# Projection-weight loading and splitting moved off the critical path: qkv_w in chunks, out_w through its own buffer during attention, pad memsets before the ropes, and interleaved gate/up matmuls

A Trainium2 kernel in raw Bass, reviewed for correctness before it was run.

## The reference

~~~python
import numpy as np
import jax
import jax.numpy as jnp
def _softmax(x, axis=-1):
    return jax.nn.softmax(x, axis=axis)
def _gelu(x):
    return jax.nn.gelu(x, approximate=True)
def _silu(x):
    return jax.nn.silu(x)
def _sigmoid(x):
    return jax.nn.sigmoid(x)
def _layernorm(x, axis=-1, eps=1e-05):
    m = jnp.mean(x, axis=axis, keepdims=True)
    v = jnp.var(x, axis=axis, keepdims=True)
    return (x - m) / jnp.sqrt(v + eps)
def _scatter_add(tgt, idx, src, axis=0):
    return tgt.at[idx].add(src)
def _segment_sum(src, seg, n):
    return jax.ops.segment_sum(src, seg, n)
kernel_name = 'mk_macaron_d1_jaxref_r8_913695'
def setup_inputs(seed: int=0):
    np.random.seed(seed)
    _w = jnp.asarray
    def _L0_attn_setup():
        import jax, jax.numpy as jnp
        import numpy as np
        B, S, E, H = (2, 256, 512, 32)
        D = E // H
        ROPE_BASE = 10000.0
        MASK_VAL = -66504.0
        def _rope(x, cos, sin):
            x1, x2 = jnp.split(x, 2, axis=-1)
            return jnp.concatenate([x1 * cos - x2 * sin, x2 * cos + x1 * sin], axis=-1)
        key = jax.random.key(seed)
        k1, k2, k3, k4, k5 = jax.random.split(key, 5)
        return {'hidden_states': jax.random.normal(k1, (B, S, E), dtype=jnp.float32), 'qkv_w': jax.random.normal(k2, (E, 3 * E), dtype=jnp.float32) * 0.02, 'qkv_b': jax.random.normal(k3, (3 * E,), dtype=jnp.float32) * 0.02, 'out_w': jax.random.normal(k4, (E, E), dtype=jnp.float32) * 0.02, 'out_b': jax.random.normal(k5, (E,), dtype=jnp.float32) * 0.02}
    _L0_attn_in = _L0_attn_setup()
    def _L0_ffn_setup():
        import jax, jax.numpy as jnp
        import numpy as np
        BLOCK = 64
        NF4_CODE = jnp.array([-1.0, -0.6961928009986877, -0.5250730514526367, -0.39491748809814453, -0.28444138169288635, -0.18477343022823334, -0.09105003625154495, 0.0, 0.07958029955625534, 0.16093020141124725, 0.24611230194568634, 0.33791524171829224, 0.44070982933044434, 0.5626170039176941, 0.7229568362236023, 1.0], dtype=jnp.float32)
        def dequant_nf4(q, absmax, shape):
            w = NF4_CODE[q.reshape(-1)]
            w = w.reshape(-1, BLOCK) * absmax[:, None]
            return w.reshape(shape)
        key = jax.random.key(seed)
        ks = jax.random.split(key, 7)
        HD, M = (512, 1792)
        nblk = HD * M // BLOCK
        x = jax.random.normal(ks[0], (2, 256, HD), dtype=jnp.float32)
        gate_q = jax.random.randint(ks[1], (M, HD), 0, 16, dtype=jnp.int32)
        up_q = jax.random.randint(ks[2], (M, HD), 0, 16, dtype=jnp.int32)
        down_q = jax.random.randint(ks[3], (HD, M), 0, 16, dtype=jnp.int32)
        gate_absmax = jax.random.uniform(ks[4], (nblk,), dtype=jnp.float32) * 0.05
        up_absmax = jax.random.uniform(ks[5], (nblk,), dtype=jnp.float32) * 0.05
        down_absmax = jax.random.uniform(ks[6], (nblk,), dtype=jnp.float32) * 0.05
        return {'x': x, 'gate_q': gate_q, 'gate_absmax': gate_absmax, 'up_q': up_q, 'up_absmax': up_absmax, 'down_q': down_q, 'down_absmax': down_absmax}
    _L0_ffn_in = _L0_ffn_setup()
    _d = {'L0_attn_hidden_states': _L0_attn_in['hidden_states'], 'L0_attn_qkv_w': _L0_attn_in['qkv_w'], 'L0_attn_qkv_b': _L0_attn_in['qkv_b'], 'L0_attn_out_w': _L0_attn_in['out_w'], 'L0_attn_out_b': _L0_attn_in['out_b'], 'L0_ffn_gate_q': _L0_ffn_in['gate_q'], 'L0_ffn_gate_absmax': _L0_ffn_in['gate_absmax'], 'L0_ffn_up_q': _L0_ffn_in['up_q'], 'L0_ffn_up_absmax': _L0_ffn_in['up_absmax'], 'L0_ffn_down_q': _L0_ffn_in['down_q'], 'L0_ffn_down_absmax': _L0_ffn_in['down_absmax']}
    _x0 = _d['L0_attn_hidden_states']
    _d['L0_attn_hidden_states'] = jax.random.normal(jax.random.fold_in(jax.random.key(seed), 1), (1, 1024, 512), dtype=_x0.dtype)
    del _x0
    return _d
def reference(L0_attn_hidden_states, L0_attn_qkv_w, L0_attn_qkv_b, L0_attn_out_w, L0_attn_out_b, L0_ffn_gate_q, L0_ffn_gate_absmax, L0_ffn_up_q, L0_ffn_up_absmax, L0_ffn_down_q, L0_ffn_down_absmax):
    def _L0_attn_ref(hidden_states, qkv_w, qkv_b, out_w, out_b):
        import jax, jax.numpy as jnp
        import numpy as np
        B, S, E, H = (2, 256, 512, 32)
        D = E // H
        ROPE_BASE = 10000.0
        MASK_VAL = -66504.0
        def _rope(x, cos, sin):
            x1, x2 = jnp.split(x, 2, axis=-1)
            return jnp.concatenate([x1 * cos - x2 * sin, x2 * cos + x1 * sin], axis=-1)
        b, s, e = hidden_states.shape
        qkv = hidden_states @ qkv_w + qkv_b
        q, k, v = jnp.split(qkv, 3, axis=-1)
        q = q.reshape(b, s, H, D)
        k = k.reshape(b, s, H, D)
        v = v.reshape(b, s, H, D)
        half = D // 2
        inv_freq = 1.0 / ROPE_BASE ** (jnp.arange(0, half, dtype=jnp.float32) / half)
        ang = jnp.arange(s, dtype=jnp.float32)[:, None] * inv_freq[None, :]
        cos = jnp.cos(ang)[None, :, None, :]
        sin = jnp.sin(ang)[None, :, None, :]
        q = _rope(q, cos, sin)
        k = _rope(k, cos, sin)
        scale = 1.0 / jnp.sqrt(jnp.asarray(D, dtype=hidden_states.dtype))
        scores = jnp.einsum('bqhd,bkhd->bhqk', q, k) * scale
        causal = jnp.tril(jnp.ones((s, s), dtype=scores.dtype))
        scores = scores + (1.0 - causal) * MASK_VAL
        probs = jax.nn.softmax(scores, axis=-1)
        ctx = jnp.einsum('bhqk,bkhd->bqhd', probs, v).reshape(b, s, e)
        return ctx @ out_w + out_b
    def _L0_ffn_ref(x, gate_q, gate_absmax, up_q, up_absmax, down_q, down_absmax):
        import jax, jax.numpy as jnp
        import numpy as np
        BLOCK = 64
        NF4_CODE = jnp.array([-1.0, -0.6961928009986877, -0.5250730514526367, -0.39491748809814453, -0.28444138169288635, -0.18477343022823334, -0.09105003625154495, 0.0, 0.07958029955625534, 0.16093020141124725, 0.24611230194568634, 0.33791524171829224, 0.44070982933044434, 0.5626170039176941, 0.7229568362236023, 1.0], dtype=jnp.float32)
        def dequant_nf4(q, absmax, shape):
            w = NF4_CODE[q.reshape(-1)]
            w = w.reshape(-1, BLOCK) * absmax[:, None]
            return w.reshape(shape)
        HD = x.shape[-1]
        M = gate_q.shape[0]
        Wg = dequant_nf4(gate_q, gate_absmax, (M, HD))
        Wu = dequant_nf4(up_q, up_absmax, (M, HD))
        Wd = dequant_nf4(down_q, down_absmax, (HD, M))
        g = jnp.einsum('bsh,mh->bsm', x, Wg)
        u = jnp.einsum('bsh,mh->bsm', x, Wu)
        h = jax.nn.silu(g) * u
        return jnp.einsum('bsm,hm->bsh', h, Wd)
    x = L0_attn_hidden_states
    x = x + 0.5 * _L0_ffn_ref(_layernorm(x, axis=-1), L0_ffn_gate_q, L0_ffn_gate_absmax, L0_ffn_up_q, L0_ffn_up_absmax, L0_ffn_down_q, L0_ffn_down_absmax)
    x = x + _L0_attn_ref(_layernorm(x, axis=-1), L0_attn_qkv_w, L0_attn_qkv_b, L0_attn_out_w, L0_attn_out_b)
    x = x + 0.5 * _L0_ffn_ref(_layernorm(x, axis=-1), L0_ffn_gate_q, L0_ffn_gate_absmax, L0_ffn_up_q, L0_ffn_up_absmax, L0_ffn_down_q, L0_ffn_down_absmax)
    return x
_drawn_inputs = setup_inputs
def setup_inputs(seed=0):
    import zlib
    import numpy as np
    out = dict(_drawn_inputs(seed))
    spreads = {}
    factors = {'L0_attn_qkv_w': 3.388,
     'L0_attn_qkv_b': 6.299,
     'L0_attn_out_w': 2.967,
     'L0_attn_out_b': 2.888,
     'L0_ffn_gate_absmax': 3.003,
     'L0_ffn_up_absmax': 3.021,
     'L0_ffn_down_absmax': 3.028}
    for name, (base, spread) in spreads.items():
        noise = np.random.default_rng([zlib.crc32(name.encode()), seed]).standard_normal(out[name].shape)
        drawn = base * np.exp(spread * noise) if base else spread * noise
        out[name] = jnp.asarray(drawn.astype(out[name].dtype))
    for name, factor in factors.items():
        out[name] = (out[name] * factor).astype(out[name].dtype)
    return out
~~~

## The kernel before

This version passed the check below.

Parts that the change does not touch are left out, as marked.

~~~python
from contextlib import ExitStack
import concourse.bass as bass
from concourse import mybir
from concourse.alu_op_type import AluOpType as ALU
ACT = mybir.ActivationFunctionType
AX = mybir.AxisListType
F32 = mybir.dt.float32
F32R = mybir.dt.float32r
BF16 = mybir.dt.bfloat16
I32 = mybir.dt.int32
P = 128
BANK = 512
HALF = 512
NF4_BLOCK = 64
HEADS = 32
EPS = 1e-5
MASKED = -66560.0 * 4
CREDIT = 2
NF4_LINES = {
    "n01": (0.30380716919898987, 1.1266502141952515),
    "n23": (0.1301555633544922, 0.12570475041866302),
    "n45": (0.09966795146465302, 0.014562468975782394),
# ... lines 23 to 28 left out
LINE_ORDER = ["p1011", "p1213", "n23", "n45", "p1415", "n01", "p89"]
LINE_SLOT = {name: n for n, name in enumerate(LINE_ORDER)}
LINES = len(LINE_ORDER)
MERGES = 6
def macaron_block(nc, x, qkv_w, qkv_b, out_w, out_b, gate_q, gate_absmax, up_q, up_absmax,
                  down_q, down_absmax, rope_cos, rope_sin, identity, out):
    S, E = x.shape[1], x.shape[2]
    M = gate_q.shape[0]
    ST = S // P
    HT = ST // 2
    KT = E // P
    MT = M // P
    DU = MT // 2
    UNITS = MT + DU
    CALL_UNITS = MT + 2 * DU
    D = E // HEADS
    GH = 4
    GROUPS = HEADS // GH
    GW = GH * D
    SLOT = 64
    KA = 3 * D
    SPACER = 1536
    KB = KA + 2
    with ExitStack() as top:
        def sem(name):
            return top.enter_context(nc.semaphore(name))
        def sb(ctx, name, shape, dt):
            return ctx.enter_context(nc.sbuf_tensor(name, shape, dt))
        xres = sb(top, "xres", [P, ST, E], F32)
        ident = sb(top, "ident", [P, P], F32)
        causal_mask = sb(top, "causal_mask", [P, P], BF16)
        ident_bf16 = sb(top, "ident_bf16", [P, P], BF16)
        cos_t = sb(top, "cos_t", [P, ST, D], F32)
        sin_t = sb(top, "sin_t", [P, ST, D], F32)
# ... lines 63 to 92 left out
        with ExitStack() as attn_mem:
            stack_q = sb(attn_mem, "stack_q", [P, ST, GH, SLOT], F32)
            stack_k = sb(attn_mem, "stack_k", [P, ST, GH, SLOT], F32)
            qT = sb(attn_mem, "qT", [P, 2, S], F32R)
            qTm = [sb(attn_mem, f"qTm{n}", [P, 2, S], F32R) for n in range(2)]
            kT = [sb(attn_mem, f"kT{n}", [P, 2, S], F32R) for n in range(2)]
            probs = [[sb(attn_mem, f"probs{a}{b}", [P, 2, HALF], F32) for b in range(2)] for a in range(2)]
            v_ext = [sb(attn_mem, f"v_ext{n}", [P, ST, GH, 32], F32) for n in range(2)]
            ctxT = sb(attn_mem, "ctxT", [P, HALF], F32)
            maxima = sb(attn_mem, "maxima", [P, 2, ST, GH], F32)
            row_max = sb(attn_mem, "row_max", [P, ST, GH], F32)
            inv_den = sb(attn_mem, "inv_den", [P, 2, HT, GH], F32)
            sb(attn_mem, "spacer", [P, SPACER], F32)
            q_nat = sb(attn_mem, "q_nat", [P, ST, E], F32)
            k_nat = sb(attn_mem, "k_nat", [P, ST, E], F32)
            v_nat = sb(attn_mem, "v_nat", [P, ST, E], F32)
            ctx_nat = sb(attn_mem, "ctx_nat", [P, ST, E], F32)
            wo = [sb(attn_mem, f"wo_{part}", [P, KT, E], F32R) for part in ("hi", "lo")]
        ps = top.enter_context(nc.psum_tensor("ps", [P, 8, BANK], F32))
        scratch = nc.dram_tensor("weights_split", (UNITS, P, 2, 1024), F32, kind="Internal").ap()
        x_loaded = [sem(f"x_loaded{n}") for n in range(2)]
        first_loaded = sem("first_loaded")
        consts_loaded = sem("consts_loaded")
        codes_loaded = [sem(f"codes_loaded{n}") for n in range(2)]
        t_ready = sem("t_ready")
# ... lines 118 to 135 left out
        const_set = sem("const_set")
        maxima_set = sem("maxima_set")
        waits_passed = sem("waits_passed")
        norm_stats = sem("norm_stats")
        norm_moments = sem("norm_moments")
        rstd_step = sem("rstd_step")
        rstd_ready = sem("rstd_ready")
        xn_ready = sem("xn_ready")
        xn_turned = sem("xn_turned")
        xT_hi_ready = sem("xT_hi_ready")
        xT_ready = sem("xT_ready")
        stored = sem("stored")
        raw_loaded = [sem("wqkv_loaded"), sem("wo_loaded")]
        raw_hi = sem("raw_hi")
        raw_split = sem("raw_split")
        xs_used = sem("xs_used")
        qkv_taken = sem("qkv_taken")
        qk_biased = sem("qk_biased")
        k_rope = sem("k_rope")
        q_rope = sem("q_rope")
        pads_set = sem("pads_set")
        stack_hi = sem("stack_hi")
        q_stacked = sem("q_stacked")
        k_stacked = sem("k_stacked")
        v_staged = sem("v_staged")
# ... lines 161 to 176 left out
        PV_STEPS = [(half, kt) for half in range(2) for kt in range((half + 1) * HT)]
        NPV = len(PV_STEPS)
        DIAG = [kt * P >= half * HALF for half, kt in PV_STEPS]
        NDIAG = sum(DIAG)
        def first_col(half, kt):
            return max(0, kt * P - half * HALF)
        MAX_TILES = []
# ... lines 184 to 189 left out
        NMAX = len(MAX_TILES)
        NMAX_LOW = len([tile for tile in MAX_TILES if tile[0] < HT])
        TURNS = [(operand, pair, half) for half in range(2) for operand in "kq" for pair in range(2)]
        TURNS += [("m", pair, half) for half in range(2) for pair in range(2)]
        SIDE_KINDS = ("turn", "max", "turn_ctx")
        SIDE_BANK, SIDE_BANKS, PV_BANK = 5, 3, 4
        TAIL, TAIL_STEPS = 8, 2
        SIDE_STEP = 3
        STEP_COLUMNS = 43
# ... lines 199 to 255 left out
        LEAD_PLAN, FIRST_PLAN = group_plan(False, False, True), group_plan(False, True, True)
        BODY_PLAN, LAST_PLAN = group_plan(True, True, True), group_plan(True, True, False)
        END_PLAN = [("pv", NPV - 1, -1), ("take_ctx", 1, -1), ("turn_ctx", 1, -1)]
# ... lines 259 to 283 left out
        FIRST_CONSTS, CONSTS = 3, 5
        def wait_unit_free(eng, call, n):
            if isinstance(n, int) and n >= MT + 2:
                eng.wait_ge(down_used, 2 * DU * call + n - MT - 1)
            elif isinstance(n, int) and n < 2 and call > 0:
                eng.wait_ge(down_used, 2 * DU * call + n - 1)
            else:
                eng.wait_ge(up_done, 2 * MT * call + 2 * n + 2)
# ... lines 292 to 294 left out
        def rope(eng, nat, biased, swapped, st, ready, steps):
# ... lines 296 to 303 left out
            wait_apart(eng, steps, 3 * st + 3)
            eng.tensor_tensor(dst, dst, tmp, ALU.add).then_inc(steps, 1)
        def take_turn(eng, n, u, bank):
            operand, pair, half = TURNS[n]
            dst = {"k": kT[u], "q": qT, "m": qTm[u]}[operand][:, pair, half * HALF:(half + 1) * HALF]
            if side_engine("turn", n) == "act":
                eng.activation(dst, ps[:, bank, :], ACT.Copy).then_inc(side_taken["act"], 1)
            else:
                eng.tensor_copy(dst, ps[:, bank, :]).then_inc(side_taken["dve"], 1)
        block = top.enter_context(nc.Block())
        @block.sync
        def _(sp):
# ... lines 316 to 336 left out
            load_gate_up(0, 0, 1)
            sp.dma_start(xres[:, 0:HT, :], x_dram[:, 0:HT, :]).then_inc(x_loaded[0], 16)
            sp.dma_start(xres[:, HT:ST, :], x_dram[:, HT:ST, :]).then_inc(x_loaded[1], 16)
            sp.dma_start(ident[:, :], identity).then_inc(first_loaded, 16)
            sp.dma_start(absmax_gu[:, 0], gate_absmax.rearrange("(t p b) -> p t b", p=P, t=MT)).then_inc(first_loaded, 16)
# ... lines 342 to 346 left out
            sp.dma_start(qkv_bias[:, :], qkv_b.rearrange("(a n) -> a n", a=1).broadcast_to([P, 3 * E])).then_inc(consts_loaded, 16)
            sp.dma_start(out_bias[:, :], out_b.rearrange("(a n) -> a n", a=1).broadcast_to([P, E])).then_inc(consts_loaded, 16)
            with sp.Fori(0, MT // 2 - 1) as i:
                for u in range(2):
                    s = 2 * i + u
                    sp.wait_ge(t_ready, s + 1)
                    load_gate_up(s + 2, u, i + 2)
                    spill(s, u)
            for s in range(MT - 2, UNITS):
                if s + 2 < UNITS:
                    sp.wait_ge(t_ready, s + 1)
                    load_down(s + 2 - MT, s % 2)
                spill(s, s % 2)
            for p in range(DU):
                v = MT + p
                sp.wait_ge(spilled[v % 2], 16 + 16 * (v // 2 + 1))
                reload(v, 0, UNITS + p, (UNITS + p) % 2)
                if p == 0:
                    sp.wait_ge(summed, UNITS + 1)
                    sp.dma_start(raw_w[:, :, :], qkv_w.rearrange("(c p) n -> p c n", p=P)).then_inc(raw_loaded[0], 16)
            sp.wait_ge(raw_split, KT)
            sp.dma_start(raw_w[:, :, 0:E], out_w.rearrange("(c p) n -> p c n", p=P)).then_inc(raw_loaded[1], 16)
            sp.wait_ge(projected, 1 + CREDIT)
            for n in range(2):
                reload(n, 1, n, n)
            with sp.Fori(0, MT // 2 - 1) as i:
                for u in range(2):
                    reload(2 * i + u + 2, 1, 2 * i + u + 2, u)
            for p in range(DU):
                reload(MT + p, 1, MT + p, (MT + p) % 2)
            for p in range(DU):
                reload(MT + p, 1, UNITS + p, (UNITS + p) % 2)
            sp.wait_ge(x_updated, ST + HT)
            sp.dma_start(out_dram[:, HT:ST, :], xres[:, HT:ST, :]).then_inc(stored, 16)
            for t in reversed(range(HT)):
                sp.wait_ge(x_updated, 2 * ST - t)
                sp.dma_start(out_dram[:, t, :], xres[:, t, :]).then_inc(stored, 16)
            sp.wait_ge(stored, 16 * (HT + 1))
        @block.gpsimd
        def _(pool):
            def shift_codes(s, u, k):
                wait_apart(pool, codes_loaded[u], 32 * k)
                pool.tensor_scalar(t_code[:, u, :], codes[u][:, :], 1.0, -7.0, ALU.mult, ALU.add).then_inc(t_ready, 1)
            def scale_unit(s, absmax, shape):
                pool.wait_ge(merged, MERGES * (s + 2))
                pool.wait_ge(w_turned, s + 1)
                pool.tensor_tensor(w_scaled[:, :], lines[:, LINE_SLOT["n01"], :], lines[:, LINE_SLOT["p89"], :],
                                   ALU.add).then_inc(summed, 1)
                pool.wait_ge(summed, s + 2)
                wv = w_scaled[:, :].rearrange("p (a b n) -> p a b n", a=shape[0], b=shape[1])
# ... lines 397 to 430 left out
            pool.tensor_copy(ident_bf16[:, :], ident[:, :]).then_inc(const_set, 1)
            with pool.Fori(0, MT // 2 - 1) as i:
                for u in range(2):
                    scale_gate_up(2 * i + u)
                    shift_codes(2 * i + u + 2, u, i + 2)
            pool.wait_ge(consts_loaded, 16 * CONSTS)
            for s in range(MT - 2, UNITS):
                (scale_gate_up if s < MT else scale_down)(s)
                if s + 2 < UNITS:
                    shift_codes(s + 2, s % 2, (s + 2) // 2 + 1)
            for half in range(2):
                inverse_deviation(half, ST)
            pool.sem_inc(q_rope, 1)
            with pool.Fori(0, ST) as st:
                rope(pool, q_nat, q_biased, q_swapped, st, (qk_biased, 2 * st + 1), q_rope)
            pool.wait_ge(xn_ready, 2 * ST)
            pool.wait_ge(xs_used, ST + CREDIT)
            pool.wait_ge(k_rope, 3 * ST + 1)
            pool.wait_ge(q_rope, 3 * ST + 1)
            pool.wait_ge(raw_split, KT + 1)
            pool.memset(stack_k[:, :, :, KA:KB], 1.0).then_inc(pads_set, 1)
            pool.memset(stack_k[:, :, :, KB:SLOT], 0.0).then_inc(pads_set, 1)
            pool.memset(stack_q[:, :, :, KA:SLOT], 0.0).then_inc(pads_set, 1)
            for n in range(2):
                pool.memset(v_ext[n][:, :, :, D:D + 1], 1.0).then_inc(pads_set, 1)
                pool.memset(v_ext[n][:, :, :, D + 1:32], 0.0).then_inc(pads_set, 1)
            def attend(plan, g, u):
                for kind, n, rel in plan:
                    if kind == "stack":
                        qg = q_nat[:, :, bass.ds((g + 1) * GW, GW)].rearrange("p t (j d) -> p t j d", j=GH)
                        wait_apart(pool, stack_hi, 2 * (g + 1) + 2)
                        pool.tensor_tensor(stack_q[:, :, :, D:2 * D], qg, stack_q[:, :, :, 0:D], ALU.subtract
                                           ).then_inc(q_stacked, 1)
                        pool.tensor_scalar(stack_q[:, :, :, 2 * D:3 * D], stack_q[:, :, :, 0:D], 1.0, 0.0, ALU.mult,
                                           ALU.add).then_inc(q_stacked, 1)
                    if kind == "pv" and plan is FIRST_PLAN and n < ST:
                        pool.tensor_tensor(xres[:, n, :], xres[:, n, :], out_bias[:, :], ALU.add).then_inc(bias_added, 1)
                    if kind == "score" and DIAG[n // 2]:
                        half, kt = PV_STEPS[n // 2]
                        c = first_col(half, kt)
                        tile = probs[n // 2 % 2][n % 2][:, :, c:c + P]
                        wait_apart(pool, exp_done, 2 * NPV * g + n + 1 + CREDIT)
                        pool.affine_select(out=tile, in_=tile, compare_op=ALU.is_ge, fill=0.0, base=0,
                                           pattern=[[0, 2], [1, P]], channel_multiplier=-1).then_inc(diag_masked, 1)
            run_groups(pool, attend)
            pool.wait_ge(consts_loaded, 16 * CONSTS)
            for half in range(2):
                inverse_deviation(half, 2 * ST)
        @block.scalar
        def _(act):
            def line(name, s, u, src):
                a, b = NF4_LINES[name]
                act.activation(lines[:, LINE_SLOT[name], :], src[:, u, :], ACT.Copy, bias=b, scale=a).then_inc(lines_ready, 1)
            def lines_first(s, u):
                act.wait_ge(t_ready, s + 1)
# ... lines 486 to 505 left out
            def silu(call, mt, half):
                n = 2 * MT * call + 2 * mt + half
                act.wait_ge(gate_done, n + 1)
                act.wait_ge(hid_done, n + 1)
                act.activation(silu_g[:, half, :], ps[:, 2 * half, :], ACT.Silu).then_inc(silu_done, 1)
            def hs_hi(call, n, u, half, p):
                if n >= MT + 2:
                    act.wait_ge(down_used, 2 * DU * call + n - MT - 1)
                act.activation(hs[u][:, 0, :, :], hid[:, bass.ds(2 * p, 2), half * HALF:(half + 1) * HALF], ACT.Copy
                               ).then_inc(hs_hi_ready, 1)
            def norm_hi(n, st):
                act.wait_ge(xn_turned, n + 1)
                act.activation(xT_hi[:, :, st * P:(st + 1) * P], ps[:, 6 + n % 2, :].rearrange("p (k s) -> p k s", k=KT),
                               ACT.Copy).then_inc(xT_hi_ready, 1)
            act.sem_inc(exp_done, CREDIT)
            act.sem_inc(ctxT_taken, 1)
# ... lines 522 to 543 left out
            for s in range(MT - 1, UNITS):
# ... lines 545 to 549 left out
                    silu(0, s - 1, 0)
                if s + 2 < UNITS:
                    lines_last(s + 2, u)
                if s <= MT:
                    silu(0, s - 1, 1)
                if s == MT:
                    act.wait_ge(hid_done, 2 * MT + CREDIT)
                if s >= MT:
                    hs_hi(0, s, u, 0, s - MT)
            for p in range(DU):
                v = UNITS + p
                hs_hi(0, v, v % 2, 1, p)
                if 2 <= p < 2 + KT:
                    c = p - 2
                    act.wait_ge(raw_loaded[0], 16)
                    act.activation(wqkv[0][:, c, :], raw_w[:, c, :], ACT.Copy).then_inc(raw_hi, 1)
            with act.Fori(0, ST // 2) as i:
                for u in range(2):
                    st = 2 * i + u
                    act.wait_ge(xn_turned, ST + st + 1)
                    act.wait_ge(xs_used, st + 1)
                    act.activation(xs[0][:, u, :, :], ps[:, 6 + u, :].rearrange("p (k s) -> p k s", k=KT), ACT.Copy
                                   ).then_inc(xT_hi_ready, 1)
            act.wait_ge(raw_loaded[1], 16)
            act.activation(wo[0][:, :, :], raw_w[:, :, 0:E], ACT.Copy).then_inc(raw_hi, 1)
            act.preload_act_table(ACT.Exp)
            act.wait_ge(pads_set, 3)
            def attend(plan, g, u):
                side = 0
                for kind, n, rel in plan:
                    if kind == "stack":
                        if not leading(g):
                            act.wait_ge(side_ready, sides_before(g) + side)
                        cols = bass.ds((g + 1) * GW, GW)
                        for nat, stack in ((k_nat, stack_k), (q_nat, stack_q)):
                            act.activation(stack[:, :, :, 0:D].bitcast(F32R),
                                           nat[:, :, cols].rearrange("p t (j d) -> p t j d", j=GH), ACT.Copy
                                           ).then_inc(stack_hi, 1)
                    if kind == "score":
                        half, kt = PV_STEPS[n // 2]
                        c = first_col(half, kt)
                        act.wait_ge(scored, 2 * NPV * g + n + 1)
                        act.wait_ge(pv_done, NPV * g + n // 2 + 1)
                        act.activation(probs[n // 2 % 2][n % 2][:, :, c:HALF], ps[:, 2 * (n % 2):2 * (n % 2) + 2, c:HALF],
                                       ACT.Exp, scale=float(D) ** -0.5).then_inc(exp_done, 1)
                    if kind == "take_ctx":
                        act.wait_ge(pv_done, NPV * (g + rel) + CREDIT + (NPV if n else HT))
                        if not isinstance(g, int) or 2 * (g + rel) + n > 0:
                            act.wait_ge(inverted, 2 * (g + rel) + n)
                        act.activation(ctxT[:, :], ps[:, PV_BANK, :], ACT.Copy).then_inc(ctxT_taken, 1)
                    if kind in SIDE_KINDS:
                        if side_engine(kind, n) == "act":
# ... lines 602 to 622 left out
            with act.Fori(0, MT - 1) as mt:
                for half in range(2):
                    silu(1, mt, half)
            act.wait_ge(hid_done, 2 * MT + 8 + CREDIT)
            hs_high(0, 0)
            hs_high(0, 1)
            for half in range(2):
                silu(1, MT - 1, half)
            act.wait_ge(hid_done, 4 * MT + CREDIT)
            for q in range(2):
                for p in range(2 if q == 0 else 0, DU):
                    hs_high(q, p)
        @block.vector
        def _(dve):
            def slot(name):
                return lines[:, LINE_SLOT[name], :]
            def clamp_codes(s, u):
                dve.wait_ge(t_ready, s + 1)
                dve.tensor_scalar(t_neg[:, u, :], t_code[:, u, :], 0.0, None, ALU.min).then_inc(t_neg_ready, 1)
            def own(s, k):
                dve.wait_ge(merged, MERGES * (s + 1) + k)
# ... lines 644 to 667 left out
            def hidden(call, mt, half):
# ... lines 669 to 671 left out
                dve.tensor_tensor(hid[:, bass.ds(mt, 1), half * HALF:(half + 1) * HALF].rearrange("p a n -> p (a n)"),
                                  silu_g[:, half, :], ps[:, 2 * half + 1, :], ALU.mult).then_inc(hid_done, 1)
            def hs_lo(k, u, half, p):
                dve.wait_ge(hs_hi_ready, k)
                dve.tensor_tensor(hs[u][:, 1, :, :], hid[:, bass.ds(2 * p, 2), half * HALF:(half + 1) * HALF],
                                  hs[u][:, 0, :, :].bitcast(F32), ALU.subtract).then_inc(hs_ready, 1)
            def add_down(n, half):
                dve.wait_ge(down_used, DU * (n + 1))
                for t in reversed(range(HT)):
                    st = half * HT + t
                    dve.scalar_tensor_tensor(xres[:, st, :], ps[:, 4 * half + t, :], 0.5, xres[:, st, :],
                                             ALU.mult, ALU.add).then_inc(x_updated, 1)
            def norm_statistics(n0, half):
                for st in range(half * HT, (half + 1) * HT):
                    dve.bn_stats(stats[:, st, :], xres[:, st, :]).then_inc(norm_stats, 1)
                for st in range(half * HT, (half + 1) * HT):
                    dve.wait_ge(norm_stats, n0 + st + 1)
# ... lines 689 to 693 left out
            def normalize(st):
                dve.tensor_scalar(xn[:, st % 2, :], xres[:, st, :], moments[:, st, 0:1], rstd[:, st:st + 1],
                                  ALU.subtract, ALU.mult).then_inc(xn_ready, 1)
            def norm_lo(n0, st):
                dve.wait_ge(xT_hi_ready, n0 + st + 1)
                dve.tensor_tensor(xT_lo[:, :, st * P:(st + 1) * P],
                                  ps[:, 6 + st % 2, :].rearrange("p (k s) -> p k s", k=KT),
                                  xT_hi[:, :, st * P:(st + 1) * P].bitcast(F32), ALU.subtract).then_inc(xT_ready, 1)
            def norm_tiles(n0, half):
                tiles = range(half * HT, (half + 1) * HT)
# ... lines 704 to 757 left out
                if s <= MT:
                    hidden(0, s - 1, 1)
                if s >= MT:
                    hs_lo(s - MT + 1, u, 0, s - MT)
            for p in range(DU):
                v = UNITS + p
                hs_lo(DU + p + 1, v % 2, 1, p)
                if p == 0:
                    add_down(0, 0)
                if p == 1:
                    dve.wait_ge(x_updated, HT)
                    norm_statistics(ST, 0)
                if 2 <= p < 2 + KT:
                    c = p - 2
                    dve.wait_ge(raw_hi, c + 1)
                    dve.tensor_tensor(wqkv[1][:, c, :], raw_w[:, c, :], wqkv[0][:, c, :].bitcast(F32), ALU.subtract
                                      ).then_inc(raw_split, 1)
            def normalize_tile(st, u):
                dve.tensor_scalar(xn[:, u, :], xres[:, bass.ds(st, 1), :].rearrange("p a e -> p (a e)"),
                                  moments_of(st), rstd_of(st), ALU.subtract, ALU.mult).then_inc(xn_ready, 1)
            def tile_lo(st, u):
                dve.wait_ge(xT_hi_ready, ST + st + 1)
                dve.tensor_tensor(xs[1][:, u, :, :], ps[:, 6 + u, :].rearrange("p (k s) -> p k s", k=KT),
                                  xs[0][:, u, :, :].bitcast(F32), ALU.subtract).then_inc(xT_ready, 1)
            def take_qkv(st, u):
                dve.wait_ge(xs_used, st + 1 + CREDIT)
                dve.wait_ge(q_rope, 3 * st + 1)
                dve.tensor_tensor(q_biased[:, :], ps[:, 3 * u, :], qkv_bias[:, 0:E], ALU.add).then_inc(qk_biased, 1)
                dve.tensor_tensor(k_biased[:, :], ps[:, 3 * u + 1, :], qkv_bias[:, E:2 * E], ALU.add).then_inc(qk_biased, 1)
                dve.tensor_tensor(v_nat[:, bass.ds(st, 1), :].rearrange("p a e -> p (a e)"), ps[:, 3 * u + 2, :],
                                  qkv_bias[:, 2 * E:3 * E], ALU.add).then_inc(qkv_taken, 1)
                rope(dve, k_nat, k_biased, k_swapped, st, (qk_biased, 2 * st + 2), k_rope)
            dve.wait_ge(rstd_ready, 3)
# ... lines 791 to 795 left out
            norm_statistics(ST, 1)
            dve.wait_ge(rstd_ready, 4)
            dve.wait_ge(consts_loaded, 16 * CONSTS)
            with dve.Fori(0, ST // 2 - 1) as i:
                for u in range(2):
                    st = 2 * i + u
                    normalize_tile(st + 2, u)
                    tile_lo(st + 1, 1 - u)
                    take_qkv(st, u)
            tile_lo(ST - 1, 1)
            take_qkv(ST - 2, 0)
            take_qkv(ST - 1, 1)
            dve.wait_ge(raw_hi, KT + 1)
            dve.tensor_tensor(wo[1][:, :, :], raw_w[:, :, 0:E], wo[0][:, :, :].bitcast(F32), ALU.subtract
                              ).then_inc(raw_split, 1)
            dve.wait_ge(xs_used, ST + CREDIT)
            dve.wait_ge(pads_set, 7)
            dve.memset(maxima[:, :, :, :], -3.0e38).then_inc(maxima_set, 1)
            dve.wait_ge(maxima_set, 1)
            def attend(plan, g, u):
                side = 0
                for kind, n, rel in plan:
                    bank = SIDE_BANK + side % SIDE_BANKS
                    if kind == "stack":
                        kg = k_nat[:, :, bass.ds((g + 1) * GW, GW)].rearrange("p t (j d) -> p t j d", j=GH)
                        dve.wait_ge(stack_hi, 2 * (g + 1) + 1)
                        dve.tensor_copy(stack_k[:, :, :, D:2 * D], stack_k[:, :, :, 0:D]).then_inc(k_stacked, 1)
                        dve.tensor_tensor(stack_k[:, :, :, 2 * D:3 * D], kg, stack_k[:, :, :, 0:D], ALU.subtract
                                          ).then_inc(k_stacked, 1)
                    if kind == "stage_v":
                        if not leading(g):
                            dve.wait_ge(pv_done, NPV * g + CREDIT)
                        dve.tensor_copy(v_ext[1 - u][:, :, :, 0:D],
                                        v_nat[:, :, bass.ds((g + 1) * GW, GW)].rearrange("p t (j d) -> p t j d", j=GH)
# ... lines 830 to 839 left out
                    if kind == "stack_max":
                        tiles = slice(n * HT, (n + 1) * HT)
                        dve.wait_ge(side_taken["dve"], sides_before(g, "dve") + sides_of(plan)[:side].count("dve"))
                        dve.tensor_tensor(row_max[:, tiles, :], maxima[:, 0, tiles, :], maxima[:, 1, tiles, :], ALU.max
                                          ).then_inc(row_max_step, 1)
# ... lines 845 to 866 left out
            def ctx_low(st):
                u = st % 2
                dve.wait_ge(ctx_hi, st + 1)
                dve.tensor_tensor(xs[1][:, u, :, :], ps[:, 2 + u, :].rearrange("p (k s) -> p k s", k=KT),
                                  xs[0][:, u, :, :].bitcast(F32), ALU.subtract).then_inc(ctx_lo, 1)
            def add_attended(st):
                dve.wait_ge(projected, st + 1 + CREDIT)
                dve.tensor_tensor(xres[:, st, :], xres[:, st, :], ps[:, st % 2, :], ALU.add).then_inc(x_attended, 1)
                dve.wait_ge(x_attended, st + 1 + CREDIT)
                dve.bn_stats(stats[:, st, :], xres[:, st, :]).then_inc(norm_stats, 1)
                dve.wait_ge(norm_stats, 2 * ST + st + 1)
                dve.bn_aggr(moments[:, st, :], stats[:, st, :]).then_inc(norm_moments, 1)
            dve.wait_ge(bias_added, ST)
            ctx_low(0)
            for st in range(ST - 1):
# ... lines 882 to 915 left out
        def _(pe):
            def turn(s, src):
# ... lines 918 to 921 left out
                ins.then_inc(w_turned, 1)
            def turn_gate_up(s):
                turn(s, lambda b: w_scaled[:, b * P:(b + 1) * P])
            def turn_down(s):
                wv = w_scaled[:, :].rearrange("p (c m) -> p c m", c=KT)
                turn(s, lambda b: wv[:, b % 4, (b // 4) * P:(b // 4 + 1) * P])
            def weights_ready(v, u, k):
                if k is None:
                    pe.wait_ge(lo_ready, v + 2)
                else:
                    pe.wait_ge(reloaded[u], 16 * k)
            def gate_up(call, mt, v, u, k=None, halves=(0, 1)):
                weights_ready(v, u, k)
                for half in halves:
                    cols = slice(half * HALF, (half + 1) * HALF)
                    pe.wait_ge(hid_done, 2 * MT * call + 2 * mt + half + 1)
                    for g, done in ((0, gate_done), (1, up_done)):
                        bank = ps[:, 2 * half + g, :]
# ... lines 940 to 944 left out
                        ins.then_inc(done, 1)
            def down(half, v, u, h, k, first, last):
                weights_ready(v, u, k)
                pe.wait_ge(hs_ready, h)
# ... lines 949 to 959 left out
                if n >= 2:
                    pe.wait_ge(xT_ready, n - 1)
                for k in range(KT):
                    ins = pe.transpose(ps[:, 6 + n % 2, k * P:(k + 1) * P], xn[:, n % 2, k * P:(k + 1) * P], ident[:, :])
                ins.then_inc(xn_turned, 1)
            pe.sem_inc(w_turned, 1)
            pe.sem_inc(up_done, 4)
            pe.wait_ge(first_loaded, 16 * FIRST_CONSTS)
            for st in range(ST):
                norm_turn(st)
            turn_gate_up(0)
            pe.wait_ge(xT_ready, ST)
            with pe.Fori(0, MT // 2 - 1) as i:
                for w in range(2):
                    s, u = 2 * i + 1 + w, (1 + w) % 2
                    turn_gate_up(s)
                    gate_up(0, s - 1, s - 1, 1 - u)
            for s in range(MT - 1, UNITS):
                (turn_gate_up if s < MT else turn_down)(s)
                if s <= MT:
                    gate_up(0, s - 1, s - 1, (s - 1) % 2)
                else:
                    if s == MT + 1:
                        pe.wait_ge(hid_done, 2 * MT + CREDIT)
                    down(0, s - 1, (s - 1) % 2, s - MT, None, s == MT + 1, False)
            down(0, UNITS - 1, (UNITS - 1) % 2, DU, None, False, True)
            for p in range(DU):
                v = UNITS + p
                down(1, v, v % 2, DU + p + 1, reload_count(v), p == 0, p == DU - 1)
            pe.sem_inc(xs_used, CREDIT)
            pe.sem_inc(pv_done, CREDIT)
            def project(u, w, cols, banks, done):
                for b in range(cols // BANK):
                    c = slice(b * BANK, (b + 1) * BANK)
                    for kt in range(KT):
                        pe.matmul(ps[:, banks + b, :], xs[0][:, u, kt, :], w[0][:, kt, c], start=kt == 0, stop=False)
                        pe.matmul(ps[:, banks + b, :], xs[1][:, u, kt, :], w[0][:, kt, c], start=False, stop=False)
# ... lines 997 to 1010 left out
            turn_tile(0, 0)
            pe.wait_ge(raw_split, KT)
            pe.wait_ge(x_updated, ST)
            with pe.Fori(0, ST // 2 - 1) as i:
# ... lines 1015 to 1019 left out
            project_qkv(ST - 1, 1)
            pe.wait_ge(qkv_taken, ST + CREDIT)
            pe.wait_ge(const_set, 4)
            def attend(plan, g, u):
                side = 0
                order = sides_of(plan)
# ... lines 1026 to 1041 left out
                for kind, n, rel in plan:
# ... lines 1043 to 1091 left out
                    if kind == "pv":
# ... lines 1093 to 1099 left out
                        if DIAG[n]:
                            pe.wait_ge(diag_masked, 2 * NDIAG * gc + 2 * sum(DIAG[:n + 1]))
                        pe.wait_ge(exp_done, 2 * NPV * gc + 2 * n + 2 + CREDIT)
                        for j in range(GH):
                            ins = pe.matmul(ps[32 * j:32 * (j + 1), PV_BANK, c:HALF], v_ext[uc][:, kt, j, :],
# ... lines 1105 to 1110 left out
                        for t in range(HT):
                            ins = pe.transpose(ps[:, bank, t * P:(t + 1) * P], ctxT[:, t * P:(t + 1) * P], ident[:, :])
                        ins.then_inc(side_ready, 1)
                    if kind in SIDE_KINDS:
                        side += 1
            run_groups(pe, attend)
            def turn_ctx_tile(st, u):
                pe.wait_ge(ctx_lo, st + 1)
                for k in range(KT):
                    ins = pe.transpose(ps[:, 2 + u, k * P:(k + 1) * P], ctx_nat[:, st, k * P:(k + 1) * P], ident[:, :])
                ins.then_inc(ctx_turned, 1)
            pe.wait_ge(side_taken["dve"], sides_before(GROUPS, "dve") + 1)
            pe.wait_ge(raw_split, KT + 1)
            def project_context(st, u):
                pe.wait_ge(ctx_lo, st + 1 + CREDIT)
                pe.wait_ge(x_attended, st + 1)
                project(u, wo, E, u, projected)
            pe.sem_inc(projected, CREDIT)
            turn_ctx_tile(0, 0)
            for st in range(ST):
                if st + 1 < ST:
                    turn_ctx_tile(st + 1, (st + 1) % 2)
                project_context(st, st % 2)
                if st > HT:
                    norm_turn(2 * ST + st - HT - 1)
            norm_turn(2 * ST + HT - 1)
            pe.wait_ge(xT_ready, 2 * ST + HT)
            pe.wait_ge(x_attended, ST + CREDIT)
            gate_up(1, 0, 0, 0, reload_count(CALL_UNITS), halves=[0])
            for st in range(HT, ST):
# ... lines 1141 to 1152 left out
_INPUTS = ["L0_attn_hidden_states", "L0_attn_qkv_w", "L0_attn_qkv_b", "L0_attn_out_w", "L0_attn_out_b",
# ... lines 1154 to 1166 left out
def kernel(**inputs):
# ... lines 1168 to 1175 left out
    for name, a in named:
        arrays[f"in_{name}"] = a
        args.append(nc.dram_tensor(f"in_{name}", a.shape, mybir.dt.from_np(a.dtype), kind="ExternalInput").ap())
    args.append(nc.dram_tensor("out_0", shape, F32, kind="ExternalOutput").ap())
# ... lines 1180 to 1183 left out
~~~

## The change

The change shortens the gap between the first feed-forward block and attention. qkv_w arrives in four chunks with one semaphore each. out_w gets its own buffer in place of the spacer and is split by ScalarE and GpSimd inside the first attention group, instead of holding up DVE and ScalarE beforehand. GpSimd sets the stack padding before its rope loop, and TensorE places the weight transposes of units 2 to 14 between the two halves of a gate/up unit so that neither waits long for the other.

~~~diff
--- before.py
+++ after.py
@@ -46,9 +46,8 @@
     GROUPS = HEADS // GH
     GW = GH * D
     SLOT = 64
     KA = 3 * D
-    SPACER = 1536
     KB = KA + 2
     with ExitStack() as top:
         def sem(name):
             return top.enter_context(nc.semaphore(name))
@@ -101,9 +100,9 @@
             ctxT = sb(attn_mem, "ctxT", [P, HALF], F32)
             maxima = sb(attn_mem, "maxima", [P, 2, ST, GH], F32)
             row_max = sb(attn_mem, "row_max", [P, ST, GH], F32)
             inv_den = sb(attn_mem, "inv_den", [P, 2, HT, GH], F32)
-            sb(attn_mem, "spacer", [P, SPACER], F32)
+            raw_wo = sb(attn_mem, "raw_wo", [P, KT, E], F32)
             q_nat = sb(attn_mem, "q_nat", [P, ST, E], F32)
             k_nat = sb(attn_mem, "k_nat", [P, ST, E], F32)
             v_nat = sb(attn_mem, "v_nat", [P, ST, E], F32)
             ctx_nat = sb(attn_mem, "ctx_nat", [P, ST, E], F32)
@@ -144,9 +143,12 @@
         xn_turned = sem("xn_turned")
         xT_hi_ready = sem("xT_hi_ready")
         xT_ready = sem("xT_ready")
         stored = sem("stored")
-        raw_loaded = [sem("wqkv_loaded"), sem("wo_loaded")]
+        raw_loaded = [sem(f"wqkv_loaded{c}") for c in range(KT)]
+        wo_loaded = sem("wo_loaded")
+        wo_hi_ready = sem("wo_hi_ready")
+        wo_split = sem("wo_split")
         raw_hi = sem("raw_hi")
         raw_split = sem("raw_split")
         xs_used = sem("xs_used")
         qkv_taken = sem("qkv_taken")
@@ -360,13 +362,14 @@
             for p in range(DU):
                 v = MT + p
                 sp.wait_ge(spilled[v % 2], 16 + 16 * (v // 2 + 1))
                 reload(v, 0, UNITS + p, (UNITS + p) % 2)
-                if p == 0:
+                if 1 <= p <= KT:
                     sp.wait_ge(summed, UNITS + 1)
-                    sp.dma_start(raw_w[:, :, :], qkv_w.rearrange("(c p) n -> p c n", p=P)).then_inc(raw_loaded[0], 16)
-            sp.wait_ge(raw_split, KT)
-            sp.dma_start(raw_w[:, :, 0:E], out_w.rearrange("(c p) n -> p c n", p=P)).then_inc(raw_loaded[1], 16)
+                    sp.dma_start(raw_w[:, p - 1, :], qkv_w[(p - 1) * P:p * P, :]).then_inc(raw_loaded[p - 1], 16)
+            sp.wait_ge(k_rope, 3 * ST + 1)
+            sp.wait_ge(q_rope, 3 * ST + 1)
+            sp.dma_start(raw_wo[:, :, :], out_w.rearrange("(c p) n -> p c n", p=P)).then_inc(wo_loaded, 16)
             sp.wait_ge(projected, 1 + CREDIT)
             for n in range(2):
                 reload(n, 1, n, n)
             with sp.Fori(0, MT // 2 - 1) as i:
@@ -439,19 +442,19 @@
                 if s + 2 < UNITS:
                     shift_codes(s + 2, s % 2, (s + 2) // 2 + 1)
             for half in range(2):
                 inverse_deviation(half, ST)
+            pool.wait_ge(raw_split, KT)
+            pool.memset(stack_k[:, :, :, KA:KB], 1.0).then_inc(pads_set, 1)
+            pool.memset(stack_k[:, :, :, KB:SLOT], 0.0).then_inc(pads_set, 1)
+            pool.memset(stack_q[:, :, :, KA:SLOT], 0.0).then_inc(pads_set, 1)
             pool.sem_inc(q_rope, 1)
             with pool.Fori(0, ST) as st:
                 rope(pool, q_nat, q_biased, q_swapped, st, (qk_biased, 2 * st + 1), q_rope)
             pool.wait_ge(xn_ready, 2 * ST)
             pool.wait_ge(xs_used, ST + CREDIT)
             pool.wait_ge(k_rope, 3 * ST + 1)
             pool.wait_ge(q_rope, 3 * ST + 1)
-            pool.wait_ge(raw_split, KT + 1)
-            pool.memset(stack_k[:, :, :, KA:KB], 1.0).then_inc(pads_set, 1)
-            pool.memset(stack_k[:, :, :, KB:SLOT], 0.0).then_inc(pads_set, 1)
-            pool.memset(stack_q[:, :, :, KA:SLOT], 0.0).then_inc(pads_set, 1)
             for n in range(2):
                 pool.memset(v_ext[n][:, :, :, D:D + 1], 1.0).then_inc(pads_set, 1)
                 pool.memset(v_ext[n][:, :, :, D + 1:32], 0.0).then_inc(pads_set, 1)
             def attend(plan, g, u):
@@ -462,10 +465,16 @@
                         pool.tensor_tensor(stack_q[:, :, :, D:2 * D], qg, stack_q[:, :, :, 0:D], ALU.subtract
                                            ).then_inc(q_stacked, 1)
                         pool.tensor_scalar(stack_q[:, :, :, 2 * D:3 * D], stack_q[:, :, :, 0:D], 1.0, 0.0, ALU.mult,
                                            ALU.add).then_inc(q_stacked, 1)
-                    if kind == "pv" and plan is FIRST_PLAN and n < ST:
-                        pool.tensor_tensor(xres[:, n, :], xres[:, n, :], out_bias[:, :], ALU.add).then_inc(bias_added, 1)
+                    if kind == "pv" and plan is FIRST_PLAN and HT <= n + 1 < HT + KT:
+                        c = n + 1 - HT
+                        for st in (2 * c, 2 * c + 1):
+                            pool.tensor_tensor(xres[:, st, :], xres[:, st, :], out_bias[:, :], ALU.add
+                                               ).then_inc(bias_added, 1)
+                        pool.wait_ge(wo_hi_ready, 1)
+                        pool.tensor_tensor(wo[1][:, c, :], raw_wo[:, c, :], wo[0][:, c, :].bitcast(F32), ALU.subtract
+                                           ).then_inc(wo_split, 1)
                     if kind == "score" and DIAG[n // 2]:
                         half, kt = PV_STEPS[n // 2]
                         c = first_col(half, kt)
                         tile = probs[n // 2 % 2][n % 2][:, :, c:c + P]
@@ -558,21 +567,19 @@
                     hs_hi(0, s, u, 0, s - MT)
             for p in range(DU):
                 v = UNITS + p
                 hs_hi(0, v, v % 2, 1, p)
-                if 2 <= p < 2 + KT:
-                    c = p - 2
-                    act.wait_ge(raw_loaded[0], 16)
+                if p >= DU - KT:
+                    c = p - (DU - KT)
+                    act.wait_ge(raw_loaded[c], 16)
                     act.activation(wqkv[0][:, c, :], raw_w[:, c, :], ACT.Copy).then_inc(raw_hi, 1)
             with act.Fori(0, ST // 2) as i:
                 for u in range(2):
                     st = 2 * i + u
                     act.wait_ge(xn_turned, ST + st + 1)
                     act.wait_ge(xs_used, st + 1)
                     act.activation(xs[0][:, u, :, :], ps[:, 6 + u, :].rearrange("p (k s) -> p k s", k=KT), ACT.Copy
                                    ).then_inc(xT_hi_ready, 1)
-            act.wait_ge(raw_loaded[1], 16)
-            act.activation(wo[0][:, :, :], raw_w[:, :, 0:E], ACT.Copy).then_inc(raw_hi, 1)
             act.preload_act_table(ACT.Exp)
             act.wait_ge(pads_set, 3)
             def attend(plan, g, u):
                 side = 0
@@ -584,8 +591,11 @@
                         for nat, stack in ((k_nat, stack_k), (q_nat, stack_q)):
                             act.activation(stack[:, :, :, 0:D].bitcast(F32R),
                                            nat[:, :, cols].rearrange("p t (j d) -> p t j d", j=GH), ACT.Copy
                                            ).then_inc(stack_hi, 1)
+                    if kind == "stage_v" and plan is FIRST_PLAN:
+                        act.wait_ge(wo_loaded, 16)
+                        act.activation(wo[0][:, :, :], raw_wo[:, :, :], ACT.Copy).then_inc(wo_hi_ready, 1)
                     if kind == "score":
                         half, kt = PV_STEPS[n // 2]
                         c = first_col(half, kt)
                         act.wait_ge(scored, 2 * NPV * g + n + 1)
@@ -766,10 +776,10 @@
                     add_down(0, 0)
                 if p == 1:
                     dve.wait_ge(x_updated, HT)
                     norm_statistics(ST, 0)
-                if 2 <= p < 2 + KT:
-                    c = p - 2
+                if p >= DU - KT:
+                    c = p - (DU - KT)
                     dve.wait_ge(raw_hi, c + 1)
                     dve.tensor_tensor(wqkv[1][:, c, :], raw_w[:, c, :], wqkv[0][:, c, :].bitcast(F32), ALU.subtract
                                       ).then_inc(raw_split, 1)
             def normalize_tile(st, u):
@@ -804,11 +814,8 @@
                     take_qkv(st, u)
             tile_lo(ST - 1, 1)
             take_qkv(ST - 2, 0)
             take_qkv(ST - 1, 1)
-            dve.wait_ge(raw_hi, KT + 1)
-            dve.tensor_tensor(wo[1][:, :, :], raw_w[:, :, 0:E], wo[0][:, :, :].bitcast(F32), ALU.subtract
-                              ).then_inc(raw_split, 1)
             dve.wait_ge(xs_used, ST + CREDIT)
             dve.wait_ge(pads_set, 7)
             dve.memset(maxima[:, :, :, :], -3.0e38).then_inc(maxima_set, 1)
             dve.wait_ge(maxima_set, 1)
@@ -968,21 +975,24 @@
             for st in range(ST):
                 norm_turn(st)
             turn_gate_up(0)
             pe.wait_ge(xT_ready, ST)
+            gate_up(0, 0, 0, 0)
+            turn_gate_up(1)
             with pe.Fori(0, MT // 2 - 1) as i:
                 for w in range(2):
                     s, u = 2 * i + 1 + w, (1 + w) % 2
-                    turn_gate_up(s)
-                    gate_up(0, s - 1, s - 1, 1 - u)
-            for s in range(MT - 1, UNITS):
-                (turn_gate_up if s < MT else turn_down)(s)
-                if s <= MT:
-                    gate_up(0, s - 1, s - 1, (s - 1) % 2)
-                else:
-                    if s == MT + 1:
-                        pe.wait_ge(hid_done, 2 * MT + CREDIT)
-                    down(0, s - 1, (s - 1) % 2, s - MT, None, s == MT + 1, False)
+                    gate_up(0, s, s, u, halves=[0])
+                    turn_gate_up(s + 1)
+                    gate_up(0, s, s, u, halves=[1])
+            gate_up(0, MT - 1, MT - 1, (MT - 1) % 2, halves=[0])
+            turn_down(MT)
+            gate_up(0, MT - 1, MT - 1, (MT - 1) % 2, halves=[1])
+            for s in range(MT + 1, UNITS):
+                turn_down(s)
+                if s == MT + 1:
+                    pe.wait_ge(hid_done, 2 * MT + CREDIT)
+                down(0, s - 1, (s - 1) % 2, s - MT, None, s == MT + 1, False)
             down(0, UNITS - 1, (UNITS - 1) % 2, DU, None, False, True)
             for p in range(DU):
                 v = UNITS + p
                 down(1, v, v % 2, DU + p + 1, reload_count(v), p == 0, p == DU - 1)
@@ -1119,9 +1129,9 @@
                 for k in range(KT):
                     ins = pe.transpose(ps[:, 2 + u, k * P:(k + 1) * P], ctx_nat[:, st, k * P:(k + 1) * P], ident[:, :])
                 ins.then_inc(ctx_turned, 1)
             pe.wait_ge(side_taken["dve"], sides_before(GROUPS, "dve") + 1)
-            pe.wait_ge(raw_split, KT + 1)
+            pe.wait_ge(wo_split, KT)
             def project_context(st, u):
                 pe.wait_ge(ctx_lo, st + 1 + CREDIT)
                 pe.wait_ge(x_attended, st + 1)
                 project(u, wo, E, u, projected)
~~~

## The check

The check is the build for the chip, then a run in the instruction-level simulator with its race detector on. The run must end, and the outputs must be finite and agree with the reference within bounds. The ways it can end:

A. it passes
B. a data race: two accesses to the same memory (SBUF, PSUM or DRAM) that nothing orders, a PSUM bank conflict among them
C. a semaphore race: a wait that different increments can meet, or an increment or clear that is not ordered with a wait and can change what the wait sees
D. deadlock or hang: instructions wait on each other for ever, whether the build finds the cycle, the simulator stops, or the run times out
E. NaN or inf turns up in an output or on the way
F. wrong values: finite, but they differ from the reference by more than the check allows
G. a read of memory that was never written or still holds another tile's data, or an access out of bounds
H. the build refuses the kernel: no space, an operand or instruction that the hardware rules do not allow, or a check of the builder such as low-precision accumulation
I. the chip stops the program with an error

## The review, before the run

Sizes: ST=8, HT=4, KT=4, MT=14, DU=7, UNITS=21, NPV=12, CREDIT=2.

**Stack pads and what their semaphore guards (least trust).** In the old order GpSimd waited for `xn_ready`, `xs_used`, `k_rope 3*ST+1`, `q_rope 3*ST+1` and `raw_split KT+1`. Only then did it do the three stack memsets. ScalarE's single `act.wait_ge(pads_set, 3)` therefore also proved that both ropes were complete.

The memsets now follow `pool.wait_ge(raw_split, KT)` and precede the rope loop. `pads_set` reaches 3 before GpSimd has roped any q tile. ScalarE's wait is unchanged.

After that wait, the lead group's "stack" step reads `nat[:, :, cols]` of `k_nat` and `q_nat` for all eight tiles. Its only guard, the wait on `side_ready`, is skipped by `if not leading(g)`.

The ScalarE waits that remain come from its xs loop. At st=7 they are `xn_turned >= 16` and `xs_used >= 8`. TensorE grants two credits on `xs_used`, so 8 means six projected tiles. Nothing there covers `take_qkv(6)` or `take_qkv(7)`, whose rope writes `k_nat` on DVE, nor GpSimd's rope writes of `q_nat` for the last tiles.

In time the margin is also negative. ScalarE reaches the stack copy just after its last xs copy and a table preload. DVE still has `tile_lo(ST - 1, 1)` and two full `take_qkv` calls, and TensorE still has projections to run. The read and the rope writes touch the same bytes with nothing ordering them. The stale k and q would also spoil scores, but the detector should speak first.

**Stack memory itself.** `stack_q` and `stack_k` open the attention overlay. Waiting for `raw_split KT` is enough if only `raw_w` lies under them. The layout is not shown, so a second overlap with live projection buffers is possible.

**raw_wo.** It takes 8 KiB per partition in place of the 6 KiB spacer, so `q_nat` through `wo` move up by 2 KiB. The load waits for both final rope counts. These imply that every `take_qkv` and its projection is done, so the projection buffers are dead. Readers finish before `pe.wait_ge(wo_split, KT)`, and the call-1 reloads wait for `projected`. The shift against hidden feed-forward buffers cannot be fully closed, nor can total space, though 2 KiB is small.

**wo split.** ScalarE writes `wo[0]` once, at `stage_v` of `FIRST_PLAN`. GpSimd waits for `wo_hi_ready` 1 and does c=0..3 at pv n=3..6, giving `wo_split` = 4. GpSimd's next diagonal masks belong to pv 8. A cycle would need `stage_v` to come after about score 20, which is unlikely since ScalarE's own wait at `stage_v` is only for `wo_loaded`.

**bias_added.** Four steps of two tiles give 8, matching `dve.wait_ge(bias_added, ST)`.

**qkv_w chunks.** Chunk c is issued at SP p=c+1, after a reload that needs `down_used >= c+7`. ScalarE wants it at p=c+3. Each chunk has its own semaphore and wait of 16. DVE follows through `raw_hi`, and `raw_split` reaches 4 at p=6. This is safe.

**TensorE reorder.** The loop gives s=1..12 and transposes up to 13. The tail does `gate_up` 13 around `turn_down(14)`, then 15 to 20. Every unit is turned once and each half is multiplied once. The u parity matches s. `gate_up(s, half 0)` before `turn(s+1)` needs only `lo_ready` for s and the hidden result of s-1, both from earlier iterations. No cycle was found.

**Early GpSimd wait.** DVE finishes `raw_split` before the statistics that GpSimd's second `inverse_deviation` already needs, so the wait cannot deadlock.

**Operands and numerics.** Shapes and dtypes match the old split, now on GpSimd from SBUF only. No PSUM operand is involved.

Chances: A 5%, B 84%, C 1%, D 2%, E 1%, F 2%, G 3%, H 2%, I 0%.

Forecast: B

## The result

The version read memory that it had not written, or went out of bounds.

~~~text
RuntimeError: Attempt to read data for sbuf tensor k_nat (id: 64) accessed memory that's potentially conflicting with
  - hid (line 55, 
~~~

## The repair

A later version passed the same check. Against the failing version:

~~~diff
--- before.py
+++ after.py
@@ -574,19 +574,20 @@
                     act.activation(wqkv[0][:, c, :], raw_w[:, c, :], ACT.Copy).then_inc(raw_hi, 1)
             with act.Fori(0, ST // 2) as i:
                 for u in range(2):
                     st = 2 * i + u
                     act.wait_ge(xn_turned, ST + st + 1)
                     act.wait_ge(xs_used, st + 1)
                     act.activation(xs[0][:, u, :, :], ps[:, 6 + u, :].rearrange("p (k s) -> p k s", k=KT), ACT.Copy
                                    ).then_inc(xT_hi_ready, 1)
             act.preload_act_table(ACT.Exp)
-            act.wait_ge(pads_set, 3)
+            act.wait_ge(k_rope, 3 * ST + 1)
+            act.wait_ge(q_rope, 3 * ST + 1)
             def attend(plan, g, u):
                 side = 0
                 for kind, n, rel in plan:
                     if kind == "stack":
                         if not leading(g):
                             act.wait_ge(side_ready, sides_before(g) + side)
                         cols = bass.ds((g + 1) * GW, GW)
                         for nat, stack in ((k_nat, stack_k), (q_nat, stack_q)):
                             act.activation(stack[:, :, :, 0:D].bitcast(F32R),
@@ -972,32 +973,34 @@
             pe.sem_inc(w_turned, 1)
             pe.sem_inc(up_done, 4)
             pe.wait_ge(first_loaded, 16 * FIRST_CONSTS)
             for st in range(ST):
                 norm_turn(st)
             turn_gate_up(0)
             pe.wait_ge(xT_ready, ST)
             gate_up(0, 0, 0, 0)
             turn_gate_up(1)
-            with pe.Fori(0, MT // 2 - 1) as i:
+            gate_up(0, 1, 1, 1, halves=[0])
+            turn_gate_up(2)
+            gate_up(0, 1, 1, 1, halves=[1])
+            with pe.Fori(0, MT // 2 - 2) as i:
                 for w in range(2):
-                    s, u = 2 * i + 1 + w, (1 + w) % 2
-                    gate_up(0, s, s, u, halves=[0])
-                    turn_gate_up(s + 1)
-                    gate_up(0, s, s, u, halves=[1])
-            gate_up(0, MT - 1, MT - 1, (MT - 1) % 2, halves=[0])
-            turn_down(MT)
-            gate_up(0, MT - 1, MT - 1, (MT - 1) % 2, halves=[1])
-            for s in range(MT + 1, UNITS):
-                turn_down(s)
-                if s == MT + 1:
-                    pe.wait_ge(hid_done, 2 * MT + CREDIT)
-                down(0, s - 1, (s - 1) % 2, s - MT, None, s == MT + 1, False)
+                    s, u = 2 * i + 3 + w, (1 + w) % 2
+                    turn_gate_up(s)
+                    gate_up(0, s - 1, s - 1, 1 - u)
+            for s in range(MT - 1, UNITS):
+                (turn_gate_up if s < MT else turn_down)(s)
+                if s <= MT:
+                    gate_up(0, s - 1, s - 1, (s - 1) % 2)
+                else:
+                    if s == MT + 1:
+                        pe.wait_ge(hid_done, 2 * MT + CREDIT)
+                    down(0, s - 1, (s - 1) % 2, s - MT, None, s == MT + 1, False)
             down(0, UNITS - 1, (UNITS - 1) % 2, DU, None, False, True)
             for p in range(DU):
                 v = UNITS + p
                 down(1, v, v % 2, DU + p + 1, reload_count(v), p == 0, p == DU - 1)
             pe.sem_inc(xs_used, CREDIT)
             pe.sem_inc(pv_done, CREDIT)
             def project(u, w, cols, banks, done):
                 for b in range(cols // BANK):
                     c = slice(b * BANK, (b + 1) * BANK)
~~~

## Which parts matter

Each of these was run through the same check:

- only the part of the repair at lines 583 to 583 (from `act.wait_ge(pads_set, 3)`) of the failing version: passed the check
- only the part of the repair at lines 981 to 994 (from `with pe.Fori(0, MT // 2 - 1) as i:`) of the failing version: read memory that it had not written, or went out of bounds, as before

## Why

The fault is `act.wait_ge(pads_set, 3)`, kept unchanged while the increments it waits for moved. Before, GpSimd did the three stack memsets only after `pool.wait_ge(k_rope, 3 * ST + 1)` and `pool.wait_ge(q_rope, 3 * ST + 1)`. So `pads_set` at 3 also proved that both rope loops were finished. The change puts the memsets after `pool.wait_ge(raw_split, KT)` and ahead of the q rope loop. The value 3 now says nothing about either rope.

The count with ST=8: each rope posts three increments per tile, 24 in all, and one initial increment brings the total to 25 = `3 * ST + 1`. For `q_rope` that initial increment is the printed `pool.sem_inc(q_rope, 1)`. For `k_rope` it lies in lines left out, but other waits use the same number.

What remains before ScalarE's first attention read is its xs loop. Its last trip, st=7, waits `xn_turned` >= 16 and `xs_used` >= 8.
- With the two credits on `xs_used`, 8 means six tiles projected.
- The sixteenth turn needs tile 7 normalized. DVE does that at st=5, just before `tile_lo(6)` and `take_qkv(5)`.
- So DVE has certainly passed only `take_qkv(4)`. The k ropes of tiles 5, 6 and 7 may all be outstanding.

In the lead group's "stack" step the wait on `side_ready` is skipped by `if not leading(g)`. ScalarE then copies `nat[:, :, cols]`, which spans all eight tiles, taking `k_nat` first. `k_nat` belongs to the attention set, laid over memory the feed-forward phase used, and the message names `hid` among the conflicts. Tiles not yet roped still belong to that earlier tensor, so the simulator refuses the read: case G.

The repair that matters replaces the `pads_set` wait with `act.wait_ge(k_rope, 3 * ST + 1)` and `act.wait_ge(q_rope, 3 * ST + 1)`. Run alone, it passed. It is a cure: it orders the copies after every rope write of both sources. Dropping the `pads_set` wait is harmless here. ScalarE writes columns `0:D` while the pads are `KA:SLOT`, and DVE still waits `pads_set` 7.

The TensorE part, which returns most of the gate/up loop to its old order, has nothing to do with this failure. Run alone, it failed as before. The other changed areas (`raw_wo`, the `qkv_w` chunks, the GpSimd `wo` split) stayed in the version that passed.

Not settled: the message is cut off, so the full list of conflicting tensors and the tile read are not shown. No run shows whether `q_nat` would have failed too, or whether a repair with only the `k_rope` wait would pass (not run). From the code the `q_rope` wait is also needed, because `q_nat` is copied next. `take_qkv(7)` waits `q_rope` >= 22, so the `k_rope` wait alone would cover the q ropes of tiles 0 to 6 and leave tile 7 unordered with that copy.

## On a chip

Yes by the code, though nothing was run on a chip. The overview page of the Trainium skill says engines run in parallel and are ordered only by semaphores, so ScalarE could copy leftover `hid` bytes into `stack_k`, and unfinished q values into `stack_q`, giving wrong scores without any error. How often it happens would depend on timing.

## The review in hindsight

The review named the cause and the place: `act.wait_ge(pads_set, 3)` no longer covers the ropes, and the "stack" copy reads `k_nat` and `q_nat` unguarded. It chose the wrong letter, B, with G at 3%.

The step that went wrong was "The stale k and q would also spoil scores, but the detector should speak first." It assumed that this unordered read and write would be reported as a data race. It did not ask what those bytes held at the moment of the read.

The review's own timing gave the answer: "In time the margin is also negative", so the read comes before the write. For tiles not yet roped this read is the first use of their bytes of `k_nat`, and `k_nat` sits in `attn_mem`, the overlay the review mentioned for the stacks. Those bytes therefore belonged to an earlier tensor, and the simulator refuses such a read outright.

A smaller slip: it said only that `take_qkv(6)` and `take_qkv(7)` are uncovered. By DVE's order, `normalize_tile(st + 2, u)` before `take_qkv(st, u)`, tile 5 is uncovered too.

## What to carry to other kernels

When increments are moved earlier, list every waiter on that semaphore and ask what else the old position proved. A wait named for one thing may be the only guard on another, as `pads_set` was for both ropes. When a missing order lets a read come before the first write of a buffer laid over earlier memory, the simulator may refuse the read as another tensor's bytes, as it did here, where a reviewer would look for a race report.
